# A change to a kernel

A Trainium2 kernel in Tile for eight cores. Each change is traced through the code before it is run; then its result is given, and at the end why.

## The inputs

From the reference program:

~~~python
kernel_name = 'mk_conv_preact_d1_conv_nchw256_61aab5'
_drawn_inputs = setup_float32
def setup_float32(seed: int = 0):
    np.random.seed(seed)
    _w = jnp.asarray
    def _rec_inputs():
        import jax
        import jax.numpy as jnp
        _gk = jax.random.key(0)
        x = -0.0002928 + 1 * jax.random.normal(jax.random.fold_in(_gk, 1), (4, 256, 64, 64), jnp.float32)
        return x
    x = _rec_inputs()
    def _L0_conv_setup():
        import jax, jax.numpy as jnp
        import numpy as np
        B, C, H, W = (4, 256, 64, 64)
        CQ = C // 4
        key = jax.random.key(0)
        k1, k2, k3, k4, k5 = jax.random.split(key, 5)
        x = jax.random.normal(k1, (B, C, H, W), dtype=jnp.float32)
        Wq = jax.random.normal(k2, (CQ, C), dtype=jnp.float32) * (1.0 / np.sqrt(C))
        Wk = jax.random.normal(k3, (CQ, C), dtype=jnp.float32) * (1.0 / np.sqrt(C))
        Wv = jax.random.normal(k4, (C, C), dtype=jnp.float32) * (1.0 / np.sqrt(C))
        gamma = jax.random.normal(k5, (1,), dtype=jnp.float32)
        return {'x': x, 'Wq': Wq, 'Wk': Wk, 'Wv': Wv, 'gamma': gamma}
    _L0_conv_all = _L0_conv_setup()
    _L0_conv_in = {k: v for k, v in _L0_conv_all.items() if k in ('Wq', 'Wk', 'Wv', 'gamma', )}
    del _L0_conv_all
    return {
        "x": x,
        "L0_conv_Wq": _L0_conv_in["Wq"],
        "L0_conv_Wk": _L0_conv_in["Wk"],
        "L0_conv_Wv": _L0_conv_in["Wv"],
        "L0_conv_gamma": _L0_conv_in["gamma"],
    }
def setup_float32(seed=0):
    import zlib
    import numpy as np
    out = dict(_drawn_inputs(seed))
    spreads = {}
    factors = {}
    for name, (base, spread) in spreads.items():
        noise = np.random.default_rng([zlib.crc32(name.encode()), seed]).standard_normal(out[name].shape)
        drawn = base * np.exp(spread * noise) if base else spread * noise
        out[name] = jnp.asarray(drawn.astype(out[name].dtype))
    for name, factor in factors.items():
        out[name] = (out[name] * factor).astype(out[name].dtype)
    return out
def setup_inputs():
    return {k: jnp.asarray(v).astype(jnp.bfloat16) for k, v in setup_float32(0).items()}
~~~

## The kernel

This version passes the check below.

~~~python
import concourse.bass as bass
from concourse import mybir
from concourse.libnrt import PhysicalAddress, get_dma_mask_from_physical, logical_to_physical_core_id
from concourse.kernels.custom_comms.mesh import tile_mesh_allgather_device
from concourse.masks import make_identity
BF16 = mybir.dt.bfloat16
F32 = mybir.dt.float32
ACTF = mybir.ActivationFunctionType
ALU = mybir.AluOpType
ET = mybir.EngineType
C, N, CQ, HALF, W = 256, 4096, 64, 2048, 256
NCH = N // 128
NBLK = HALF // W
NQ = NCH // 4
SHIFT = -30.0
NBN = 4
GROUP = [list(range(8))]
DSCALE, DLIMIT = 2.0 ** -40, 2.0 ** 60
def input_shard_spec():
    return {"x": (("core_a", "core_b"), None, None, None)}
def kernel(tc, ins, outs):
    nc = tc.nc
    x = ins["x"]
    out = outs[0]
    xf = x.rearrange("o (k p) h w -> (o p) k (h w)", p=128)
    outv = out.rearrange("b (k p) h w -> b p k (h w)", p=128)
    pid = nc.sync.partition_id()
    with (
        tc.sbuf_pool(name="big", bufs=1) as big,
        tc.sbuf_pool(name="pp", bufs=3) as ppool,
        tc.sbuf_pool(name="work", bufs=2) as work,
        tc.psum_pool(name="ps", bufs=1) as ps,
    ):
        recv = [big.tile([128, 7, 2, W], BF16, name=f"recv{b}") for b in range(NBLK - 1)]
        outt = [big.tile([128, 2, W], BF16, name=f"outt{b}") for b in range(NBLK - 1)]
        recl = [big.tile([128, 7, W], BF16, name=f"recl{t}") for t in range(2)]
        outl = [big.tile([128, W], BF16, name=f"outl{t}") for t in range(2)]
        xs = big.tile([128, 2, N], BF16, name="xs")
        tres = big.tile([128, 2, HALF], F32, name="tres")
        xT = big.tile([128, NCH, 2, 130], BF16, name="xT")
        f2 = big.tile([128, NCH // 2, 128], BF16, name="f2")
        g2 = big.tile([128, HALF], BF16, name="g2")
        wqk = big.tile([128, C], BF16, name="wqk")
        wv = big.tile([128, 2, C], BF16, name="wv")
        w32 = big.tile([128, 2, 4, CQ], BF16, name="w32")
        wb = big.tile([128, 2, 4, CQ], BF16, name="wb")
        wvb = big.tile([128, 2, C], BF16, name="wvb")
        ident = big.tile([128, 128], BF16, name="ident")
        ones = big.tile([128, 512], BF16, name="ones")
        bd = big.tile([128, 16, 8], F32, name="bd")
        gam = big.tile([128, 1], BF16, name="gam")
        junk = [big.tile([128, 128], F32, name=f"junk{k}") for k in range(2)]
        st = big.tile([128, 2, NBN, 6], F32, name="st")
        mv = big.tile([128, 2, 2], F32, name="mv")
        e2b = big.tile([128, 2, 2], F32, name="e2b")
        nb = big.tile([128, 2], F32, name="nb")
        chk = big.tile([128, NBLK], F32, name="chk")
        okj = big.tile([128, NBLK], F32, name="okj")
        okc = big.tile([128, 1], F32, name="okc")
        every = big.tile([128, 8, 1], F32, name="every")
        ones32 = big.tile([128, 1], F32, name="ones32")
        fsum = big.tile([1, 1], F32, name="fsum")
        bad = big.tile([1, 1], mybir.dt.int32, name="bad")
        e2 = big.tile([128, 2, 2], F32, name="e2")
        gsb = big.tile([128, 2, 2], F32, name="gsb")
        m2 = big.tile([128, 2], F32, name="m2")
        vg = big.tile([128, 2], F32, name="vg")
        a = big.tile([128, 2], F32, name="a")
        ga = big.tile([128, 2], F32, name="ga")
        a1 = big.tile([128, 2], F32, name="a1")
        bb = big.tile([128, 2], F32, name="bb")
        nm = big.tile([128, 2, 3], BF16, name="nm")
        nhalf = big.tile([128, 2], F32, name="nhalf")
        bias = big.tile([128, 2, 3], F32, name="bias")
        gbias = big.tile([128, 1], F32, name="gbias")
        cst = big.tile([128, 2], F32, name="cst")
        moff = nc.sync.snap((pid % 2) * HALF)
        ooff = nc.sync.snap(HALF - (pid % 2) * HALF)
        nc.scalar.dma_start(out=wqk[0:CQ, :], in_=ins["L0_conv_Wq"][:, :])
        nc.scalar.dma_start(out=wqk[CQ:128, :], in_=ins["L0_conv_Wk"][:, :])
        for q in range(8):
            off = (moff if q < 4 else ooff) + (q % 4) * 512
            nc.sync.dma_start(out=xs[:, :, q * 512:(q + 1) * 512], in_=xf[:, :, bass.ds(off, 512)])
        nc.sync.dma_start(out=wv[:], in_=ins["L0_conv_Wv"].rearrange("(t p) c -> p t c", p=128))
        nc.sync.dma_start(out=gam[:], in_=ins["L0_conv_gamma"].rearrange("(o g) -> o g", o=1).to_broadcast([128, 1]))
        nc.vector.memset(ones[:], 1.0)
        make_identity(nc, ident[:])
        nc.vector.memset(xT[:, :, :, 128:129], 1.0)
        nc.gpsimd.memset(bd[:], 1.0 / (8 * N))
        nc.gpsimd.affine_select(out=bd[:], in_=bd[:], compare_op=ALU.is_ge, fill=0.0, base=0,
                                pattern=[[-8, 16], [0, 8]], channel_multiplier=1)
        nc.gpsimd.affine_select(out=bd[:], in_=bd[:], compare_op=ALU.is_ge, fill=0.0, base=7,
                                pattern=[[8, 16], [0, 8]], channel_multiplier=-1)
        nc.gpsimd.memset(nhalf[:], -0.5)
        nc.gpsimd.memset(ones32[:], 1.0)
        with tc.manual_schedule(engines={ET.PE, ET.Activation, ET.DVE}):
            wu = ps.tile([128, 512], F32, name="wu", offset=7 * 2048)
            def warm(n):
                for i in range(n):
                    nc.tensor.matmul(wu[:], ones[:, 0:128], ones[:], start=True, stop=True)
            warm(5)
            tw = ps.tile([128, 2, 128], BF16, name="tw", offset=6 * 2048)
            for k in range(2):
                nc.tensor.transpose(tw[:, k, :], wqk[:, k * 128:(k + 1) * 128], ident[:])
            for k in range(2):
                nc.scalar.copy(w32[:, k, :, :].rearrange("p (h d) c -> p h d c", d=2),
                               tw[:, k, :].rearrange("p (h o c) -> p h o c", h=2, o=1).to_broadcast([128, 2, 2, CQ]))
            G = [ps.tile([128, 129], F32, name=f"G{k}", offset=(4 + k) * 2048) for k in range(2)]
            def gram(q):
                for i in range(4):
                    for k in range(2):
                        ch = 4 * q + i
                        nc.tensor.matmul(G[k][:], xT[:, ch, k, 0:128], xT[:, ch, k, 0:129],
                                         start=(ch == 4 * NBN), stop=(ch == NCH - 1))
            def transposes(q, bank):
                tx = ps.tile([128, 4, 2, 128], BF16, name=f"tx{q}", offset=bank * 2048)
                for i in range(4):
                    for k in range(2):
                        ch = 4 * q + i
                        nc.tensor.transpose(tx[:, i, k, :], xs[:, k, ch * 128:(ch + 1) * 128], ident[:])
                return tx
            def xt_evac(q, tx, i0, i1, eng):
                (nc.scalar.copy if eng == "a" else nc.vector.tensor_copy)(xT[:, 4 * q + i0:4 * q + i1, :, 0:128], tx[:, i0:i1, :, :])
            def stats(q):
                for k in range(2):
                    nc.vector.bn_stats(st[:, k, q, :], xs[:, k, q * 512:(q + 1) * 512])
            tx0 = transposes(0, 0)
            xt_evac(0, tx0, 0, 4, "a")
            stats(0)
            tx1 = transposes(1, 1)
            xt_evac(1, tx1, 0, 4, "a")
            stats(1)
            tx2 = transposes(2, 2)
            xt_evac(2, tx2, 0, 4, "a")
            stats(2)
            stats(3)
            tx4 = transposes(4, 3)
            xt_evac(4, tx4, 0, 4, "a")
            tx5 = transposes(5, 0)
            xt_evac(5, tx5, 0, 4, "v")
            tx6 = transposes(6, 1)
            gram(4)
            xt_evac(6, tx6, 0, 2, "a")
            xt_evac(6, tx6, 2, 4, "v")
            tx7 = transposes(7, 2)
            xt_evac(7, tx7, 0, 2, "a")
            xt_evac(7, tx7, 2, 4, "v")
            gram(5)
            cnt = 512.0 * NBN
            for k in range(2):
                nc.vector.bn_aggr(mv[:, k, :], st[:, k, :, :])
            nc.vector.tensor_mul(e2b[:, :, 1], mv[:, :, 0], mv[:, :, 0])
            nc.vector.tensor_scalar(e2b[:, :, 0], mv[:, :, 0], cnt, None, ALU.mult)
            nc.vector.tensor_add(e2b[:, :, 1], e2b[:, :, 1], mv[:, :, 1])
            nc.vector.tensor_scalar(nb[:], mv[:, :, 0], -cnt / N, None, ALU.mult)
            nc.vector.tensor_scalar(e2b[:, :, 1], e2b[:, :, 1], cnt, None, ALU.mult)
            gram(6)
            gram(7)
            gs = ps.tile([128, 2, 2], F32, name="gs", offset=6 * 2048)
            tx3 = transposes(3, 3)
            nc.tensor.matmul(gs[:], bd[:].rearrange("p g e -> p (g e)"), e2b[:], start=True, stop=False)
            xt_evac(3, tx3, 0, 4, "a")
            for k in range(2):
                nc.vector.scalar_tensor_tensor(junk[k][:], G[k][:, 0:128], 1.0, ident[:], ALU.mult, ALU.mult, accum_out=e2[:, k, 1:2])
                nc.vector.tensor_copy(e2[:, k, 0:1], G[k][:, 128:129])
            nc.tensor.matmul(gs[:], bd[:].rearrange("p g e -> p (g e)"), e2[:], start=False, stop=True)
            warm(7)
            nc.vector.tensor_copy(gsb[:], gs[:])
            nc.vector.tensor_mul(m2[:], gsb[:, :, 0], gsb[:, :, 0])
            nc.vector.scalar_tensor_tensor(vg[:], gsb[:, :, 1], 1e-5, m2[:], ALU.add, ALU.subtract)
            nc.gpsimd.tensor_tensor(a[:], vg[:], nhalf[:], ALU.pow)
            mg = gsb[:, :, 0]
            nc.vector.tensor_scalar(nm[:, :, 0], mg, -1.0, None, ALU.mult)
            nc.vector.scalar_tensor_tensor(nm[:, :, 2], e2[:, :, 0], -1.0 / N, nb[:], ALU.mult, ALU.add)
            nc.vector.scalar_tensor_tensor(nm[:, :, 1], mg, -1.0, nm[:, :, 0], ALU.mult, ALU.subtract)
            for h in range(2):
                for k in range(2):
                    nc.vector.tensor_scalar(wb[:, k, 2 * h:2 * h + 2, :], w32[:, k, 2 * h:2 * h + 2, :], a[:, k:k + 1], None, ALU.mult)
            pj_n = [0]
            def pjtile():
                bank = (4, 5, 6, 7, 5, 4, 6, 6, 7, 6)[pj_n[0]]
                pj_n[0] += 1
                return ps.tile([128, 512], F32, name=f"pj{pj_n[0]}", offset=bank * 2048)
            def mm_f(grp, pj=None, r0=0, r1=4):
                pj = pjtile() if pj is None else pj
                xg = [xs[:, k, grp * 1024:(grp + 1) * 1024].rearrange("p (r j c) -> p r j c", j=2, c=128) for k in range(2)]
                for k in range(2):
                    for j in range(2):
                        nc.tensor.matmul(pj[64 * j:64 * j + 64, r0 * 128:r1 * 128], wb[:, k, j, :], xg[k][:, r0:r1, j, :],
                                         start=(k == 0), stop=(k == 1), skip_group_check=True)
                return pj
            def mm_g(grp, pj=None, c0=0, c1=512):
                pj = pjtile() if pj is None else pj
                for k in range(2):
                    for j in range(2):
                        nc.tensor.matmul(pj[64 * j:64 * j + 64, c0:c1], wb[:, k, 2 + j, :], xs[:, k, grp * 512 + c0:grp * 512 + c1],
                                         start=(k == 0), stop=(k == 1), skip_group_check=True)
                return pj
            def mm_bias(w):
                for j in range(2):
                    for k in range(2):
                        nc.tensor.matmul(bp[64 * j:64 * j + 64, w, :], wb[:, k, 2 * w + j, :], nm[:, k, :], start=(k == 0), stop=(k == 1),
                                         skip_group_check=True)
            def evac(dst, src, b, eng):
                if eng == "a":
                    nc.scalar.activation(dst, src, ACTF.Identity, bias=b)
                else:
                    nc.vector.tensor_scalar(dst, src, b, None, ALU.add)
            def f_cols(grp, lo=0, hi=4):
                return f2[:, 4 * grp + lo:4 * grp + hi, :].rearrange("p r c -> p (r c)")
            def proj_f(grp, eng):
                evac(f_cols(grp), mm_f(grp)[:], bias[:, 0, 2:3], eng)
            def proj_g(grp, eng):
                evac(g2[:, grp * 512:(grp + 1) * 512], mm_g(grp)[:], gbias[:], eng)
            bp = ps.tile([128, 2, 3], F32, name="bp", offset=3 * 2048)
            mm_bias(0)
            pf = mm_f(0, r1=2)
            nc.vector.tensor_copy(bias[:, 0, :], bp[:, 0, :])
            mm_bias(1)
            pg = mm_g(0, c1=W)
            nc.vector.tensor_copy(bias[:, 1, :], bp[:, 1, :])
            nc.vector.tensor_add(gbias[:], bias[:, 1, 0:1], bias[:, 1, 1:2])
            evac(f_cols(0, 0, 2), pf[:, 0:256], bias[:, 0, 2:3], "a")
            evac(g2[:, 0:W], pg[:, 0:W], gbias[:], "v")
            pf1 = mm_f(0, pjtile(), r0=2)
            evac(f_cols(0, 2, 4), pf1[:, 256:512], bias[:, 0, 2:3], "a")
            pf2 = mm_f(1)
            def vconst1():
                tv = ps.tile([128, 2, 2, 128], BF16, name="tv", offset=7 * 2048)
                for k in range(2):
                    for t in range(2):
                        nc.tensor.transpose(tv[:, k, t, :], wv[:, t, k * 128:(k + 1) * 128], ident[:])
                nc.vector.tensor_scalar(ga[:], a[:], gam[:, 0:1], None, ALU.mult)
                nc.vector.tensor_scalar(a1[:], a[:], 1.0, None, ALU.add)
                nc.vector.scalar_tensor_tensor(bb[:], mg, -1.0, a[:], ALU.mult, ALU.mult)
                for k in range(2):
                    nc.vector.tensor_scalar(wvb[:, k, :], tv[:, k, :, :].rearrange("p t c -> p (t c)"), ga[:, k:k + 1], None, ALU.mult)
            def vconst2():
                cp = ps.tile([128, 2, 2], F32, name="cp", offset=6 * 2048)
                for t in range(2):
                    for k in range(2):
                        nc.tensor.matmul(cp[:, t, :], wvb[:, k, t * 128:(t + 1) * 128], nm[:, k, 0:2], start=(k == 0), stop=(k == 1))
                nc.vector.tensor_add(cst[:], cp[:, :, 0], bb[:])
                nc.vector.tensor_add(cst[:], cp[:, :, 1], cst[:])
                for k in range(2):
                    nc.gpsimd.tensor_scalar(tres[:, k, :], xs[:, k, 0:HALF], a1[:, k:k + 1], cst[:, k:k + 1], ALU.mult, ALU.add)
            steps = [(b, q) for b in range(NBLK) for q in range(NQ)]
            ptile = {}
            accs = {}
            tree = {}
            def scores(s):
                b, q = steps[s]
                S = ps.tile([128, 2, 2, W], F32, name=f"S{s}", offset=(s % 2) * 4096)
                for i in range(2):
                    for j in range(2):
                        ch = 4 * q + 2 * i + j
                        nc.tensor.matmul(S[:, j, i, :], f2[64 * j:64 * j + 64, ch // 2, :],
                                         g2[64 * j:64 * j + 64, b * W:(b + 1) * W], start=True, stop=True)
                if s % 2 == 0:
                    ptile[s // 2] = ppool.tile([128, 2, 2, 2, W], BF16, name="P")
                nc.scalar.activation(ptile[s // 2][:, s % 2, :, :, :], S[:], ACTF.Exp, bias=SHIFT)
            def sums(s):
                b, q = steps[s]
                if q % 2 == 0 or (b == NBLK - 1 and q == NQ - 1):
                    return
                P = ptile[s // 2]
                u = work.tile([128, 2, 2, W], BF16, name="u1")
                nc.vector.tensor_add(u[:], P[:, 0, :, :, :], P[:, 1, :, :, :])
                if q % 4 == 1:
                    tree[1] = u
                else:
                    u2 = work.tile([128, 2, 2, W], BF16, name="u2")
                    nc.vector.tensor_add(u2[:], tree[1][:], u[:])
                    if q == 3:
                        tree[2] = u2
                    else:
                        tree[("u4", b)] = fold(tree[2], u2)
            def fold(p, r):
                u3 = work.tile([128, 2, 2, W], BF16, name="u3")
                nc.vector.tensor_add(u3[:], p[:], r[:])
                u4 = work.tile([128, 2, W], BF16, name="u4")
                nc.vector.tensor_add(u4[:], u3[:, 0, :, :], u3[:, 1, :, :])
                u5 = work.tile([128, W], BF16, name="u5")
                nc.vector.tensor_add(u5[:], u4[:, 0, :], u4[:, 1, :])
                return u5
            def pv(s):
                b, q = steps[s]
                if q == 0:
                    accs[b] = [ps.tile([128, 2, W], F32, name=f"acc{b}_{j}", offset=(4 + 2 * (b % 2) + j) * 2048)
                               for j in range(2)]
                P = ptile[s // 2]
                for jj in range(2):
                    for i in range(2):
                        ch = 4 * q + 2 * i + jj
                        for k in range(2):
                            for j in range(2):
                                nc.tensor.matmul(accs[b][j][:, k, :], xT[64 * j:64 * j + 64, ch, k, 0:128],
                                                 P[64 * j:64 * j + 64, s % 2, jj, i, :],
                                                 start=(ch == 0 and k == 0), stop=(ch == NCH - 1), skip_group_check=True)
            def check(b, d, rd):
                j = work.tile([128, W], F32, name="cj")
                nc.vector.scalar_tensor_tensor(j[:, 0:d.shape[1]], d, DSCALE, rd, ALU.mult, ALU.add, accum_out=chk[:, b:b + 1])
            def epilogue1(b):
                ysb = work.tile([128, 2, W], F32, name="ysb")
                nc.scalar.copy(ysb[:], accs[b][1][:])
                y = work.tile([128, 2, W], BF16, name="y")
                nc.vector.tensor_add(y[:], accs[b][0][:], ysb[:])
                return y
            def epilogue2(b, y):
                base = 4 + 2 * (b % 2)
                u4 = tree[("u4", b)]
                rep = ps.tile([128, W], F32, name=f"rep{b}", offset=base * 2048)
                nc.tensor.matmul(rep[:], ones[:, 0:128], u4[:], start=True, stop=True)
                o = ps.tile([128, 2, W], F32, name=f"o{b}", offset=(base + 1) * 2048)
                for t in range(2):
                    for k in range(2):
                        nc.tensor.matmul(o[:, t, :], wvb[:, k, t * 128:(t + 1) * 128], y[:, k, :],
                                         start=(k == 0), stop=(k == 1))
                rd = work.tile([128, 1, W], F32, name="rd")
                nc.vector.reciprocal(rd[:, 0, :], rep[:])
                check(b, rep[:], rd[:, 0, :])
                om = work.tile([128, 2, W], F32, name="om")
                nc.vector.tensor_tensor(om[:], o[:], rd[:].to_broadcast([128, 2, W]), ALU.mult)
                nc.vector.tensor_add(outt[b][:], om[:], tres[:, :, b * W:(b + 1) * W])
            def last_denominator(b):
                P = ptile[(len(steps) - 1) // 2]
                parts = [u[:, jj, i, :] for u in (tree[2], tree[1], P[:, 0], P[:, 1]) for jj in range(2) for i in range(2)]
                dT = ps.tile([128, 2], F32, name="dT", offset=4 * 2048)
                for mt in range(2):
                    for n, p in enumerate(parts):
                        nc.tensor.matmul(dT[:, mt:mt + 1], p[:, mt * 128:(mt + 1) * 128], ones[:, 0:1],
                                         start=(n == 0), stop=(n == len(parts) - 1))
                rd = work.tile([128, 2], F32, name="rdT")
                nc.vector.reciprocal(rd[:], dT[:])
                check(b, dT[:], rd[:])
                nc.vector.tensor_scalar(okj[:], chk[:], DLIMIT, None, ALU.is_lt, ALU.add, accum_out=okc[:])
                dhi = work.tile([128, 2], BF16, name="dhi")
                nc.vector.tensor_copy(dhi[:], rd[:])
                dlo = work.tile([128, 2], F32, name="dlo")
                nc.vector.tensor_sub(dlo[:], rd[:], dhi[:])
                diag = work.tile([128, 2, 2, 128], BF16, name="diag")
                for mt in range(2):
                    nc.vector.tensor_scalar(diag[:, 0, mt, :], ident[:], rd[:, mt:mt + 1], None, ALU.mult)
                    nc.vector.tensor_scalar(diag[:, 1, mt, :], ident[:], dlo[:, mt:mt + 1], None, ALU.mult)
                return diag
            def last_epilogue(b, diag):
                y = work.tile([128, 2, W], BF16, name="y")
                ysb = work.tile([128, 2, W], F32, name="ysb")
                o = [ps.tile([128, W], F32, name=f"ol{t}", offset=t * 2048) for t in range(2)]
                rr = ps.tile([128, 2, 128], F32, name="rr", offset=5 * 2048)
                for h in range(2):
                    nc.tensor.matmul(rr[:], ones[:, 0:128], diag[:, h, :, :], start=(h == 0), stop=(h == 1))
                for k in range(2):
                    nc.scalar.copy(ysb[:, k, :], accs[b][1][:, k, :])
                    nc.vector.tensor_add(y[:, k, :], accs[b][0][:, k, :], ysb[:, k, :])
                rd = work.tile([128, W], F32, name="rdl")
                nc.scalar.copy(rd[:], rr[:].rearrange("p t m -> p (t m)"))
                for k in range(2):
                    for t in range(2):
                        nc.tensor.matmul(o[t][:], wvb[:, k, t * 128:(t + 1) * 128], y[:, k, :], start=(k == 0), stop=(k == 1))
                for t in range(2):
                    om = work.tile([128, W], F32, name="oml")
                    nc.vector.tensor_tensor(om[:], o[t][:], rd[:], ALU.mult)
                    nc.vector.tensor_add(outl[t][:], om[:], tres[:, t, b * W:(b + 1) * W])
            pend = {}
            ns = len(steps)
            scores(0)
            scores(1)
            evac(f_cols(1), pf2[:], bias[:, 0, 2:3], "v")
            pg = mm_g(0, pjtile(), c0=W)
            evac(g2[:, W:512], pg[:, W:512], gbias[:], "v")
            proj_f(2, "v")
            proj_f(3, "v")
            issued = 2
            for s in range(ns):
                b, q = steps[s]
                while issued < min(s + 3, ns):
                    scores(issued)
                    issued += 1
                sums(s)
                if s == ns - 1:
                    rd_last = last_denominator(b)
                pv(s)
                if b == 0 and q == 3:
                    vconst1()
                    proj_g(1, "v")
                if b == 0 and q == 5:
                    vconst2()
                    proj_g(2, "v")
                    proj_g(3, "v")
                if b > 0 and q == 2:
                    epilogue2(b - 1, pend[b - 1])
                if q == NQ - 1 and b < NBLK - 1:
                    pend[b] = epilogue1(b)
            last_epilogue(NBLK - 1, rd_last)
        pieces = [(recv[b][:], outt[b][:], lambda r, b=b: recv[b][:, r, :, :], (0, 1), b) for b in range(NBLK - 1)]
        pieces += [(recl[t][:], outl[t][:], lambda r, t=t: recl[t][:, r, :], (t,), NBLK - 1) for t in range(2)]
        with tc.collective(replica_groups=GROUP, sems=len(pieces) + 1,
                           shared_outs=[p[0] for p in pieces] + [every[:]]) as cc:
            def gather(part, first):
                for arm in tc.SwitchCoreId([ET.Pool, ET.SP], n=256):
                    par = arm.node_id_4 & 1
                    rank = arm.logical % 8
                    base = arm.logical - rank
                    tgt = logical_to_physical_core_id(base, par, trn_type="TRN2")
                    pa = PhysicalAddress.from_phys(tgt)
                    if not rank and first:
                        cc.wait_entry_barrier(synchronizes=[p[0] for p in pieces])
                    def own_store(src, kk, b):
                        cols = slice(b * W, (b + 1) * W)
                        own = outv[0, :, :, cols] if len(kk) == 2 else outv[0, :, kk[0], cols]
                        nc.sync.dma_start(out=own, in_=src)
                    if not rank and not first:
                        for i in part:
                            own_store(pieces[i][1], pieces[i][3], pieces[i][4])
                    for i in part:
                        rall, src, slot, kk, b = pieces[i]
                        if rank:
                            mask = get_dma_mask_from_physical(int(arm) % 128, tgt)
                            cc.remote_dma(slot(rank - 1), src, remote_sem=cc.sems[i],
                                          pid=pa.pnc, routing_id=arm.pa.rid, dma_engine_mask=mask)
                            continue
                        tot = 0
                        for r in range(1, 8):
                            sp = logical_to_physical_core_id(base + r, par, trn_type="TRN2")
                            tot += bin(get_dma_mask_from_physical(sp, tgt)).count("1")
                        if first:
                            own_store(src, kk, b)
                        cc.wait_inc(cc.sems[i], tot, acquire=[rall])
                        for k in kk:
                            got = rall[:, :, k, :] if len(kk) == 2 else rall
                            for h in (1, 0):
                                m0 = h * HALF + b * W
                                nc.sync.dma_start(out=outv[1 - h:4, :, k, m0:m0 + W].rearrange("b p m -> p b m"),
                                                  in_=got[:, 1 - h::2, :])
            gather(range(0, NBLK - 1), True)
            inc = cc.remote_dma_broadcast_einops(every[:], okc[:], remote_sem=cc.sems[len(pieces)], repeat="R p f -> S p R f")
            gather(range(NBLK - 1, NBLK + 1), False)
            cc.wait_inc(cc.sems[len(pieces)], inc, acquire=[every[:]])
        fl = ps.tile([1, 8], F32, name="fl", offset=3 * 2048)
        nc.tensor.matmul(fl[:], ones32[:], every[:].rearrange("p r f -> p (r f)"), start=True, stop=True)
        nc.vector.tensor_reduce(fsum[:], fl[:], mybir.AxisListType.X, ALU.add)
        nc.vector.tensor_scalar(bad[:], fsum[:], 8.0 * 128 * NBLK - 0.5, None, ALU.is_lt)
        any_bad = nc.values_load(bad[0:1, 0:1], min_val=0, max_val=1)
        with tc.If(any_bad > 0):
            with tc.sbuf_pool(name="slow", bufs=1) as slow:
                for b in range(NBLK):
                    cols = slice(b * W, (b + 1) * W)
                    neg = slow.tile([128, 2, 2, 128], BF16, name="neg")
                    for mt in range(2):
                        mx = slow.tile([128, 8], F32, name="mx")
                        for grp in range(4):
                            for j in range(2):
                                ST = ps.tile([128, 512], F32, name=f"ST{grp}{j}{mt}{b}", offset=(grp % 2 * 2 + j) * 2048)
                                nc.tensor.matmul(ST[:], g2[64 * j:64 * j + 64, b * W + mt * 128:b * W + (mt + 1) * 128],
                                                 f2[64 * j:64 * j + 64, 4 * grp:4 * grp + 4, :].rearrange("p r c -> p (r c)"),
                                                 start=True, stop=True)
                                nc.vector.tensor_reduce(mx[:, 2 * grp + j:2 * grp + j + 1], ST[:], mybir.AxisListType.X, ALU.max)
                        top = slow.tile([128, 1], F32, name="top")
                        nc.vector.tensor_reduce(top[:], mx[:], mybir.AxisListType.X, ALU.max)
                        thi = slow.tile([128, 1], BF16, name="thi")
                        nc.vector.tensor_scalar(thi[:], top[:], -1.0, None, ALU.mult)
                        nhi = slow.tile([128, 1], F32, name="nhi")
                        nc.vector.tensor_copy(nhi[:], thi[:])
                        nlo = slow.tile([128, 1], F32, name="nlo")
                        nc.vector.scalar_tensor_tensor(nlo[:], top[:], -1.0, nhi[:], ALU.mult, ALU.subtract)
                        nc.vector.tensor_scalar(neg[:, 0, mt, :], ident[:], nhi[:], None, ALU.mult)
                        nc.vector.tensor_scalar(neg[:, 1, mt, :], ident[:], nlo[:], None, ALU.mult)
                    ya = [ps.tile([128, W], F32, name=f"ya{k}{b}", offset=(4 + k) * 2048) for k in range(2)]
                    da = ps.tile([128, W], F32, name=f"da{b}", offset=6 * 2048)
                    for ch in range(NCH):
                        j = ch % 2
                        first, last = ch == 0, ch == NCH - 1
                        S = ps.tile([128, W], F32, name=f"Sx{ch}{b}", offset=(ch % 4) * 2048)
                        nc.tensor.matmul(S[:], f2[64 * j:64 * j + 64, ch // 2, :], g2[64 * j:64 * j + 64, cols], start=True, stop=False)
                        for h in range(2):
                            nc.tensor.matmul(S[:], ones[:, 0:128], neg[:, h, :, :], start=False, stop=(h == 1))
                        P = slow.tile([128, W], BF16, name=f"Px{ch % 2}")
                        nc.scalar.activation(P[:], S[:], ACTF.Exp)
                        for k in range(2):
                            nc.tensor.matmul(ya[k][:], xT[:, ch, k, 0:128], P[:], start=first, stop=last)
                        nc.tensor.matmul(da[:], ones[:, 0:128], P[:], start=first, stop=last)
                    y = slow.tile([128, 2, W], BF16, name="yx")
                    for k in range(2):
                        nc.vector.tensor_copy(y[:, k, :], ya[k][:])
                    rd = slow.tile([128, 1, W], F32, name="rdx")
                    nc.vector.reciprocal(rd[:, 0, :], da[:])
                    o = ps.tile([128, 2, W], F32, name=f"ox{b}", offset=7 * 2048)
                    for t in range(2):
                        for k in range(2):
                            nc.tensor.matmul(o[:, t, :], wvb[:, k, t * 128:(t + 1) * 128], y[:, k, :], start=(k == 0), stop=(k == 1))
                    om = slow.tile([128, 2, W], F32, name="omx")
                    nc.vector.tensor_tensor(om[:], o[:], rd[:].to_broadcast([128, 2, W]), ALU.mult)
                    ob = slow.tile([128, 2 * W], BF16, name="ob")
                    nc.vector.tensor_add(ob[:].rearrange("p (k m) -> p k m", k=2), om[:], tres[:, :, cols])
                    got = slow.tile([128, 8, 2 * W], BF16, name="gotx")
                    tile_mesh_allgather_device(tc, got[:], ob[:], "R p f -> S p R f", replica_groups=GROUP)
                    for r in range(8):
                        m0 = (r % 2) * HALF + b * W
                        nc.sync.dma_start(out=outv[r // 2, :, :, m0:m0 + W],
                                          in_=got[:, r, :].rearrange("p (k m) -> p k m", k=2))
~~~

## The check

Each version is built for the chip and then run in the instruction-level simulator with its race detector on. The run must end, and the outputs must be finite and agree with the reference within bounds. A version can fail by a data race, a semaphore race, a deadlock, NaN or inf, wrong values, a read of memory that it has not written, or a refusal by the build. The simulator fills memory that was never written with NaN and refuses most reads of bytes that still belong to an earlier tile. Tile gives a tile its slot at its first write; tiles of one tag take their slots in the order in which the code first writes them, while other ready work may be reordered; a deadlock over slots is found when the kernel is built.

## Change 1, to the kernel above

~~~diff
--- before.py
+++ after.py
@@ -24,7 +24,6 @@
     out = outs[0]
     xf = x.rearrange("o (k p) h w -> (o p) k (h w)", p=128)
     outv = out.rearrange("b (k p) h w -> b p k (h w)", p=128)
-    pid = nc.sync.partition_id()
     with (
         tc.sbuf_pool(name="big", bufs=1) as big,
         tc.sbuf_pool(name="pp", bufs=3) as ppool,
@@ -36,10 +35,13 @@
         recl = [big.tile([128, 7, W], BF16, name=f"recl{t}") for t in range(2)]
         outl = [big.tile([128, W], BF16, name=f"outl{t}") for t in range(2)]
         xs = big.tile([128, 2, N], BF16, name="xs")
+        xm = big.tile([128, 2, HALF], BF16, name="xm")
         tres = big.tile([128, 2, HALF], F32, name="tres")
         xT = big.tile([128, NCH, 2, 130], BF16, name="xT")
         f2 = big.tile([128, NCH // 2, 128], BF16, name="f2")
-        g2 = big.tile([128, HALF], BF16, name="g2")
+        g2 = big.tile([128, 512], BF16, name="g2")
+        gt = [big.tile([128, W], BF16, name=f"gt{i}") for i in range(3)]
+        gx = [big.tile([128, W], BF16, name=f"gx{i}") for i in range(3)]
         wqk = big.tile([128, C], BF16, name="wqk")
         wv = big.tile([128, 2, C], BF16, name="wv")
         w32 = big.tile([128, 2, 4, CQ], BF16, name="w32")
@@ -74,15 +76,17 @@
         bias = big.tile([128, 2, 3], F32, name="bias")
         gbias = big.tile([128, 1], F32, name="gbias")
         cst = big.tile([128, 2], F32, name="cst")
+        for q in range(8):
+            nc.sync.dma_start(out=xs[:, :, q * 512:(q + 1) * 512], in_=xf[:, :, q * 512:(q + 1) * 512])
+            if q == 1:
+                nc.scalar.dma_start(out=wqk[0:CQ, :], in_=ins["L0_conv_Wq"][:, :])
+                nc.scalar.dma_start(out=wqk[CQ:128, :], in_=ins["L0_conv_Wk"][:, :])
+        pid = nc.sync.partition_id()
         moff = nc.sync.snap((pid % 2) * HALF)
-        ooff = nc.sync.snap(HALF - (pid % 2) * HALF)
-        nc.scalar.dma_start(out=wqk[0:CQ, :], in_=ins["L0_conv_Wq"][:, :])
-        nc.scalar.dma_start(out=wqk[CQ:128, :], in_=ins["L0_conv_Wk"][:, :])
-        for q in range(8):
-            off = (moff if q < 4 else ooff) + (q % 4) * 512
-            nc.sync.dma_start(out=xs[:, :, q * 512:(q + 1) * 512], in_=xf[:, :, bass.ds(off, 512)])
+        nc.sync.dma_start(out=xm[:, :, 0:512], in_=xf[:, :, bass.ds(moff, 512)])
         nc.sync.dma_start(out=wv[:], in_=ins["L0_conv_Wv"].rearrange("(t p) c -> p t c", p=128))
         nc.sync.dma_start(out=gam[:], in_=ins["L0_conv_gamma"].rearrange("(o g) -> o g", o=1).to_broadcast([128, 1]))
+        nc.sync.dma_start(out=xm[:, :, 512:HALF], in_=xf[:, :, bass.ds(moff + 512, HALF - 512)])
         nc.vector.memset(ones[:], 1.0)
         make_identity(nc, ident[:])
         nc.vector.memset(xT[:, :, :, 128:129], 1.0)
@@ -94,58 +98,61 @@
         nc.gpsimd.memset(nhalf[:], -0.5)
         nc.gpsimd.memset(ones32[:], 1.0)
         with tc.manual_schedule(engines={ET.PE, ET.Activation, ET.DVE}):
-            wu = ps.tile([128, 512], F32, name="wu", offset=7 * 2048)
+            wu_n = [0]
             def warm(n):
+                wu_n[0] += 1
+                wu = ps.tile([128, 512], F32, name=f"wu{wu_n[0]}", offset=7 * 2048)
                 for i in range(n):
                     nc.tensor.matmul(wu[:], ones[:, 0:128], ones[:], start=True, stop=True)
             warm(5)
+            G = [ps.tile([128, 129], F32, name=f"G{k}", offset=(4 + k) * 2048) for k in range(2)]
+            def gram(q):
+                for i in range(4):
+                    for k in range(2):
+                        ch = 4 * q + i
+                        nc.tensor.matmul(G[k][:], xT[:, ch, k, 0:128], xT[:, ch, k, 0:129],
+                                         start=(ch == 4 * NBN), stop=(ch == NCH - 1))
+            def transposes(q, bank):
+                tx = ps.tile([128, 4, 2, 128], BF16, name=f"tx{q}", offset=bank * 2048)
+                for i in range(4):
+                    for k in range(2):
+                        ch = 4 * q + i
+                        nc.tensor.transpose(tx[:, i, k, :], xs[:, k, ch * 128:(ch + 1) * 128], ident[:])
+                return tx
+            def xt_evac(q, tx, i0, i1, eng):
+                (nc.scalar.copy if eng == "a" else nc.vector.tensor_copy)(xT[:, 4 * q + i0:4 * q + i1, :, 0:128], tx[:, i0:i1, :, :])
+            def stats(q):
+                for k in range(2):
+                    nc.vector.bn_stats(st[:, k, q, :], xs[:, k, q * 512:(q + 1) * 512])
+            def halves(q, b0, b1):
+                tx = [ps.tile([128, 2, 2, 128], BF16, name=f"tx{q}_{h}", offset=bk * 2048) for h, bk in enumerate((b0, b1))]
+                for i in range(4):
+                    for k in range(2):
+                        ch = 4 * q + i
+                        nc.tensor.transpose(tx[i // 2][:, i % 2, k, :], xs[:, k, ch * 128:(ch + 1) * 128], ident[:])
+                nc.scalar.copy(xT[:, 4 * q:4 * q + 2, :, 0:128], tx[0][:])
+                nc.vector.tensor_copy(xT[:, 4 * q + 2:4 * q + 4, :, 0:128], tx[1][:])
+            for q in range(NBN):
+                stats(q)
+            tx0 = transposes(0, 0)
+            xt_evac(0, tx0, 0, 4, "a")
+            tx1 = transposes(1, 1)
+            xt_evac(1, tx1, 0, 4, "a")
+            tx2 = transposes(2, 2)
             tw = ps.tile([128, 2, 128], BF16, name="tw", offset=6 * 2048)
             for k in range(2):
                 nc.tensor.transpose(tw[:, k, :], wqk[:, k * 128:(k + 1) * 128], ident[:])
             for k in range(2):
                 nc.scalar.copy(w32[:, k, :, :].rearrange("p (h d) c -> p h d c", d=2),
                                tw[:, k, :].rearrange("p (h o c) -> p h o c", h=2, o=1).to_broadcast([128, 2, 2, CQ]))
-            G = [ps.tile([128, 129], F32, name=f"G{k}", offset=(4 + k) * 2048) for k in range(2)]
-            def gram(q):
-                for i in range(4):
-                    for k in range(2):
-                        ch = 4 * q + i
-                        nc.tensor.matmul(G[k][:], xT[:, ch, k, 0:128], xT[:, ch, k, 0:129],
-                                         start=(ch == 4 * NBN), stop=(ch == NCH - 1))
-            def transposes(q, bank):
-                tx = ps.tile([128, 4, 2, 128], BF16, name=f"tx{q}", offset=bank * 2048)
-                for i in range(4):
-                    for k in range(2):
-                        ch = 4 * q + i
-                        nc.tensor.transpose(tx[:, i, k, :], xs[:, k, ch * 128:(ch + 1) * 128], ident[:])
-                return tx
-            def xt_evac(q, tx, i0, i1, eng):
-                (nc.scalar.copy if eng == "a" else nc.vector.tensor_copy)(xT[:, 4 * q + i0:4 * q + i1, :, 0:128], tx[:, i0:i1, :, :])
-            def stats(q):
-                for k in range(2):
-                    nc.vector.bn_stats(st[:, k, q, :], xs[:, k, q * 512:(q + 1) * 512])
-            tx0 = transposes(0, 0)
-            xt_evac(0, tx0, 0, 4, "a")
-            stats(0)
-            tx1 = transposes(1, 1)
-            xt_evac(1, tx1, 0, 4, "a")
-            stats(1)
-            tx2 = transposes(2, 2)
-            xt_evac(2, tx2, 0, 4, "a")
-            stats(2)
-            stats(3)
-            tx4 = transposes(4, 3)
+            tx3 = transposes(3, 3)
+            tx4 = transposes(4, 7)
             xt_evac(4, tx4, 0, 4, "a")
             tx5 = transposes(5, 0)
-            xt_evac(5, tx5, 0, 4, "v")
-            tx6 = transposes(6, 1)
+            xt_evac(5, tx5, 0, 4, "a")
+            halves(6, 1, 6)
             gram(4)
-            xt_evac(6, tx6, 0, 2, "a")
-            xt_evac(6, tx6, 2, 4, "v")
-            tx7 = transposes(7, 2)
-            xt_evac(7, tx7, 0, 2, "a")
-            xt_evac(7, tx7, 2, 4, "v")
-            gram(5)
+            halves(7, 0, 7)
             cnt = 512.0 * NBN
             for k in range(2):
                 nc.vector.bn_aggr(mv[:, k, :], st[:, k, :, :])
@@ -154,11 +161,13 @@
             nc.vector.tensor_add(e2b[:, :, 1], e2b[:, :, 1], mv[:, :, 1])
             nc.vector.tensor_scalar(nb[:], mv[:, :, 0], -cnt / N, None, ALU.mult)
             nc.vector.tensor_scalar(e2b[:, :, 1], e2b[:, :, 1], cnt, None, ALU.mult)
+            gram(5)
             gram(6)
             gram(7)
             gs = ps.tile([128, 2, 2], F32, name="gs", offset=6 * 2048)
-            tx3 = transposes(3, 3)
             nc.tensor.matmul(gs[:], bd[:].rearrange("p g e -> p (g e)"), e2b[:], start=True, stop=False)
+            warm(1)
+            xt_evac(2, tx2, 0, 4, "a")
             xt_evac(3, tx3, 0, 4, "a")
             for k in range(2):
                 nc.vector.scalar_tensor_tensor(junk[k][:], G[k][:, 0:128], 1.0, ident[:], ALU.mult, ALU.mult, accum_out=e2[:, k, 1:2])
@@ -189,13 +198,26 @@
                         nc.tensor.matmul(pj[64 * j:64 * j + 64, r0 * 128:r1 * 128], wb[:, k, j, :], xg[k][:, r0:r1, j, :],
                                          start=(k == 0), stop=(k == 1), skip_group_check=True)
                 return pj
-            def mm_g(grp, pj=None, c0=0, c1=512):
-                pj = pjtile() if pj is None else pj
+            def mm_g(c0, c1, pj):
                 for k in range(2):
                     for j in range(2):
-                        nc.tensor.matmul(pj[64 * j:64 * j + 64, c0:c1], wb[:, k, 2 + j, :], xs[:, k, grp * 512 + c0:grp * 512 + c1],
+                        nc.tensor.matmul(pj[64 * j:64 * j + 64, c0:c1], wb[:, k, 2 + j, :], xm[:, k, c0:c1],
                                          start=(k == 0), stop=(k == 1), skip_group_check=True)
-                return pj
+            def proj_g(i):
+                pj = pjtile()
+                for k in range(2):
+                    for j in range(2):
+                        c0 = (2 * i + 2 + j) * W
+                        nc.tensor.matmul(pj[64 * j:64 * j + 64, 0:W], wb[:, k, 2 + j, :], xm[:, k, c0:c0 + W],
+                                         start=(k == 0), stop=(k == 1), skip_group_check=True)
+                evac(gt[i][:], pj[:, 0:W], gbias[:], "v")
+                for j in range(2):
+                    nc.sync.dma_start(out=gx[i][64 * j:64 * j + 64, :], in_=gt[i][64 - 64 * j:128 - 64 * j, :])
+            def g_cols(j, b, c0=0, c1=W):
+                if b < 2:
+                    return g2[64 * j:64 * j + 64, b * W + c0:b * W + c1]
+                src = gt if b % 2 == j else gx
+                return src[b // 2 - 1][64 * j:64 * j + 64, c0:c1]
             def mm_bias(w):
                 for j in range(2):
                     for k in range(2):
@@ -210,14 +232,13 @@
                 return f2[:, 4 * grp + lo:4 * grp + hi, :].rearrange("p r c -> p (r c)")
             def proj_f(grp, eng):
                 evac(f_cols(grp), mm_f(grp)[:], bias[:, 0, 2:3], eng)
-            def proj_g(grp, eng):
-                evac(g2[:, grp * 512:(grp + 1) * 512], mm_g(grp)[:], gbias[:], eng)
             bp = ps.tile([128, 2, 3], F32, name="bp", offset=3 * 2048)
             mm_bias(0)
             pf = mm_f(0, r1=2)
             nc.vector.tensor_copy(bias[:, 0, :], bp[:, 0, :])
             mm_bias(1)
-            pg = mm_g(0, c1=W)
+            pg = pjtile()
+            mm_g(0, W, pg)
             nc.vector.tensor_copy(bias[:, 1, :], bp[:, 1, :])
             nc.vector.tensor_add(gbias[:], bias[:, 1, 0:1], bias[:, 1, 1:2])
             evac(f_cols(0, 0, 2), pf[:, 0:256], bias[:, 0, 2:3], "a")
@@ -243,7 +264,7 @@
                 nc.vector.tensor_add(cst[:], cp[:, :, 0], bb[:])
                 nc.vector.tensor_add(cst[:], cp[:, :, 1], cst[:])
                 for k in range(2):
-                    nc.gpsimd.tensor_scalar(tres[:, k, :], xs[:, k, 0:HALF], a1[:, k:k + 1], cst[:, k:k + 1], ALU.mult, ALU.add)
+                    nc.gpsimd.tensor_scalar(tres[:, k, :], xm[:, k, :], a1[:, k:k + 1], cst[:, k:k + 1], ALU.mult, ALU.add)
             steps = [(b, q) for b in range(NBLK) for q in range(NQ)]
             ptile = {}
             accs = {}
@@ -255,7 +276,7 @@
                     for j in range(2):
                         ch = 4 * q + 2 * i + j
                         nc.tensor.matmul(S[:, j, i, :], f2[64 * j:64 * j + 64, ch // 2, :],
-                                         g2[64 * j:64 * j + 64, b * W:(b + 1) * W], start=True, stop=True)
+                                         g_cols(j, b), start=True, stop=True)
                 if s % 2 == 0:
                     ptile[s // 2] = ppool.tile([128, 2, 2, 2, W], BF16, name="P")
                 nc.scalar.activation(ptile[s // 2][:, s % 2, :, :, :], S[:], ACTF.Exp, bias=SHIFT)
@@ -344,20 +365,19 @@
                     nc.vector.tensor_scalar(diag[:, 1, mt, :], ident[:], dlo[:, mt:mt + 1], None, ALU.mult)
                 return diag
             def last_epilogue(b, diag):
-                y = work.tile([128, 2, W], BF16, name="y")
-                ysb = work.tile([128, 2, W], F32, name="ysb")
+                yj = [work.tile([128, 2, W], BF16, name=f"yl{j}") for j in range(2)]
                 o = [ps.tile([128, W], F32, name=f"ol{t}", offset=t * 2048) for t in range(2)]
                 rr = ps.tile([128, 2, 128], F32, name="rr", offset=5 * 2048)
                 for h in range(2):
                     nc.tensor.matmul(rr[:], ones[:, 0:128], diag[:, h, :, :], start=(h == 0), stop=(h == 1))
                 for k in range(2):
-                    nc.scalar.copy(ysb[:, k, :], accs[b][1][:, k, :])
-                    nc.vector.tensor_add(y[:, k, :], accs[b][0][:, k, :], ysb[:, k, :])
+                    nc.vector.tensor_copy(yj[0][:, k, :], accs[b][0][:, k, :])
+                    nc.scalar.copy(yj[1][:, k, :], accs[b][1][:, k, :])
                 rd = work.tile([128, W], F32, name="rdl")
                 nc.scalar.copy(rd[:], rr[:].rearrange("p t m -> p (t m)"))
-                for k in range(2):
-                    for t in range(2):
-                        nc.tensor.matmul(o[t][:], wvb[:, k, t * 128:(t + 1) * 128], y[:, k, :], start=(k == 0), stop=(k == 1))
+                for t in range(2):
+                    for n, (k, j) in enumerate(((0, 0), (0, 1), (1, 1), (1, 0))):
+                        nc.tensor.matmul(o[t][:], wvb[:, k, t * 128:(t + 1) * 128], yj[j][:, k, :], start=(n == 0), stop=(n == 3))
                 for t in range(2):
                     om = work.tile([128, W], F32, name="oml")
                     nc.vector.tensor_tensor(om[:], o[t][:], rd[:], ALU.mult)
@@ -367,7 +387,8 @@
             scores(0)
             scores(1)
             evac(f_cols(1), pf2[:], bias[:, 0, 2:3], "v")
-            pg = mm_g(0, pjtile(), c0=W)
+            pg = pjtile()
+            mm_g(W, 512, pg)
             evac(g2[:, W:512], pg[:, W:512], gbias[:], "v")
             proj_f(2, "v")
             proj_f(3, "v")
@@ -383,11 +404,11 @@
                 pv(s)
                 if b == 0 and q == 3:
                     vconst1()
-                    proj_g(1, "v")
+                    proj_g(0)
                 if b == 0 and q == 5:
                     vconst2()
-                    proj_g(2, "v")
-                    proj_g(3, "v")
+                    proj_g(1)
+                    proj_g(2)
                 if b > 0 and q == 2:
                     epilogue2(b - 1, pend[b - 1])
                 if q == NQ - 1 and b < NBLK - 1:
@@ -452,7 +473,7 @@
                         for grp in range(4):
                             for j in range(2):
                                 ST = ps.tile([128, 512], F32, name=f"ST{grp}{j}{mt}{b}", offset=(grp % 2 * 2 + j) * 2048)
-                                nc.tensor.matmul(ST[:], g2[64 * j:64 * j + 64, b * W + mt * 128:b * W + (mt + 1) * 128],
+                                nc.tensor.matmul(ST[:], g_cols(j, b, mt * 128, (mt + 1) * 128),
                                                  f2[64 * j:64 * j + 64, 4 * grp:4 * grp + 4, :].rearrange("p r c -> p (r c)"),
                                                  start=True, stop=True)
                                 nc.vector.tensor_reduce(mx[:, 2 * grp + j:2 * grp + j + 1], ST[:], mybir.AxisListType.X, ALU.max)
@@ -472,7 +493,7 @@
                         j = ch % 2
                         first, last = ch == 0, ch == NCH - 1
                         S = ps.tile([128, W], F32, name=f"Sx{ch}{b}", offset=(ch % 4) * 2048)
-                        nc.tensor.matmul(S[:], f2[64 * j:64 * j + 64, ch // 2, :], g2[64 * j:64 * j + 64, cols], start=True, stop=False)
+                        nc.tensor.matmul(S[:], f2[64 * j:64 * j + 64, ch // 2, :], g_cols(j, b), start=True, stop=False)
                         for h in range(2):
                             nc.tensor.matmul(S[:], ones[:, 0:128], neg[:, h, :, :], start=False, stop=(h == 1))
                         P = slow.tile([128, W], BF16, name=f"Px{ch % 2}")
~~~

### Trace

1. The hunks in order.
 - `pid` moves below the x loads. `xs` is now loaded in natural order with static offsets, and `wqk` is loaded on the scalar queue at q == 1.
 - New `xm` [128,2,2048] holds the core's own half. `g2` shrinks to 512 columns, and `gt`/`gx` (three each, [128,256]) are added.
 - `wu` becomes one tile per `warm` call in bank 7. `tw` moves after tx2. tx3 is made early in bank 3, tx4 goes to bank 7, and `halves` uses banks 1/6 and 0/7. tx2 and tx3 are evacuated late.
 - `mm_g` reads `xm`. The new `proj_g(i)` makes two blocks, one per partition half, and swaps halves by DMA into `gx`. `g_cols` selects the source.
 - `tres` reads `xm`. `last_epilogue` drops the sum and runs four matmuls per t. The slow path uses `g_cols`.

2. Space growth per partition: xm 2*2048*2 = 8192 B; g2 drops 4096 to 1024; gt and gx add 6*512 = 3072; yl0 and yl1 add 2 tags * 2 bufs * 1024 = 4096. Net is 12288 B.
 Big before: recv 3*7168 = 21504; outt 3*1024 = 3072; recl 2*3584 = 7168; outl 1024; xs 16384; tres 16384; xT 32*260*2 = 16640; f2 4096; g2 4096; weights wqk 512, wv 1024, w32 1024, wb 1024, wvb 1024; ident 256; ones 1024; bd 512; junk 1024; smalls under 1 KiB. About 98.5 KiB.
 pp is 3*4096 = 12288. Work is 2*(u1 2048, u2 2048, u3 2048, u4 1024, u5 512, cj 1024, ysb 2048, y 1024, rd 1024, om 2048, diag 1024, rdl 1024, oml 1024, smalls), about 36 KiB. The sum is near 147 KiB, and the growth gives about 159 KiB; slow adds about 22 KiB. This stays well under the roughly 208 KiB that the Trainium skill's SBUF page calls usable.

3. Does natural order keep `xT`, `f2` and the score chunks consistent? `f2` comes from `xs` through `mm_f`, and `xT` from `xs` through `transposes` and `halves`; both use chunk ch of the same array. Softmax sums over all keys, so the order is free. Queries come from `xm` at moff, the own half. `tres` takes xm[:, :, 0:2048], and the output stores use the rank's half. Statistics cover xs 0..2047 by `bn_stats` and 2048..4095 by `gram`. All N positions are counted once.

4. Load coverage of `xm`: 0:512 and 512:2048, with moff+512+1536 at most 4096. `mm_g` reads 0:256 and 256:512; `proj_g` i = 0 reads c0 = 512, 768; i = 2 reads 1536, 1792. All are written.
 The dynamic slice with a snapped register has the form `bass.ds(moff + 512, HALF - 512)`, as the former loop used `off` plus a constant.

5. `wqk` still lands before `tw` by tracked dependency. The scalar DMAs stand before the manual block, hence likely ahead of its ACT work. `memset` on `ones` precedes `warm`.

6. PSUM banks in the transposes phase: wu1 bank 7, tx0 0, tx1 1, tx2 2, tw 6, tx3 3, tx4 7, tx5 0, tx6_0 1, tx6_1 6, G 4 and 5, tx7_0 0, tx7_1 7, gs 6, wu2 7, wu3 7, bp 3, pj per list.
 Each new owner waits for the release of the previous one. tx5 in 0 waits for xt_evac(0) on ACT, issued earlier. tx6_0 in bank 1 waits for xt_evac(1), and tx6_1 in 6 waits for the two w32 copies. tx7_0 in 0 waits for xt_evac(5), and tx7_1 in 7 waits for xt_evac(4). All precede in code order.
 Bytes: a whole tx is 4*2*128*2 = 2048, one bank; a half is 1024.

7. Could manual order form a cycle? ACT order: evac 0, evac 1, w32 copies, evac 4, evac 5, halves 6, halves 7, evac 2, evac 3. PE order: warm, tx0, tx1, tx2, tw, tx3, tx4, tx5, tx6, gram4, tx7, gram5, 6, 7, gs, warm(1), second gs matmul, warm(7). Halves 7's copies need only tx7. gram(6) reads the chunks that ACT and DVE copy in halves 6. DVE order: stats 0..3, half 6, half 7, bn_aggr and the rest, then e2. Every edge points backward in issue order.
 gs takes bank 6 after the DVE copy of tx6_1. wu2 takes bank 7 after the DVE copy of tx7_1. wu2 is never read, and wu3 replaces it on the same engine, just as wu1's last matmul precedes tx4's transposes. TensorE writes land in issue order by the PSUM page.

8. Does `warm(1)` between the two gs matmuls disturb the gs accumulation? Its start clears bits in bank 7 only; gs is in bank 6. The group survives.
 G: start at ch == 16, and chunks run 16..31 in order across gram 4..7. tx7 transposes in between touch banks 0 and 7, not 4 and 5.

9. tx2 (bank 2) and tx3 (bank 3) are held until late ACT copies. bp in bank 3 comes after tx3's evacuation. S tiles: S0 uses offset 0, banks 0-1; S1 uses 4096, banks 2-3. S1 must wait for tx2 and bp, whose readers precede it in code.

10. The pj sequence (4,5,6,7,5,4,6,6,7,6): mm_f(0) first takes 4, pg 5, pf1 6, pf2 7, pg second 5, proj_f(2) 4, proj_f(3) 6, proj_g(0) 6, proj_g(1) 7, proj_g(2) 6: ten calls, ten entries.
 acc0 takes banks 4 and 5 at pv(0), after the proj_f(2) evacuation and the second pg. tv takes 7 after pf2 is evacuated; cp takes 6 after proj_g(0). proj_g(1) takes 7 after tv, and proj_g(2) takes 6 after proj_g(1), with cp read by then. acc1 takes 6, 7 at b = 1, q = 0.
 For the second pg, mm_g(W, 512) writes columns 256..511 of all 128 partitions and the evacuation reads exactly those.

11. `proj_g` layout: j = 0 writes partitions 0..63 with block 2i+2 from wb slot 2, and j = 1 writes 64..127 with block 2i+3 from wb slot 3. w32 holds [h, d] with both d copies equal, so slots 2 and 3 are the same Wk·a. `gbias` has both partition halves equal, since the bias matmuls with j 0 and 1 use equal slots. Thus gt[i] holds block 2i+2 low and 2i+3 high. Moving the c0 blocks between j does not change the accumulation: quadrants 0-1 and 2-3 are separate, k = 0 starts, k = 1 stops.

12. The swap: gx[i][0:64] = gt[i][64:128] and gx[i][64:128] = gt[i][0:64]. `g_cols(j, b)`: b = 2, j = 0 gives gt[0] low, block 2; b = 2, j = 1 gives gx[0] high, which is gt low, block 2. b = 3, j = 1: gt[0] high, block 3; j = 0: gx low, block 3. Index b // 2 - 1 needs NBLK at most 8: HALF/W = 8, so b = 7 uses 2.
 This corrects step 2, where NBLK was taken as 4.

13. Space again with NBLK = 8: recv 7*7168 = 50176 and outt 7*1024 = 7168, adding 32768 to the big pool. The total becomes about 159 + 32 = 191 KiB, with slow on top. Slow: neg 1024, mx, top, thi, nhi, nlo five padded small ones, Px0/Px1 1024, yx 1024, rdx 1024, omx 2048, ob 1024, gotx 8192: about 15.5 KiB. The total, near 206 KiB, needs bytes.
 Big after: 50176 + 7168 + 7168 + 1024 = 65536; xs 16384, xm 8192, tres 16384, xT 16640, f2 4096 = 61696; g2, gt, gx 4096; wqk 512, wv, w32, wb, wvb 4096; ident 256, ones 1024, bd 512, gam 32, junk 1024 = 7456; st 2*4*6*4 = 192; mv 32, e2b 32, nb 32, chk, okj 64, okc 32, every 32, ones32, fsum, bad 96, e2, gsb 64, m2, vg, a, ga, a1, bb 192, nm 32, nhalf 32, bias 32, gbias 32, cst 32 = 896. Sum 139680.
 pp 12288. Work per buf: u1, u2, u3 6144; u4 1024; u5 512; cj 1024; ysb 2048; y 1024; rd 1024; om 2048; rdT, dhi, dlo 96; diag 1024; yl 2048; rdl, oml 2048 = 20064; twice is 40128. Sum 192096. Slow 1024 + 160 + 1024 + 1024 + 1024 + 2048 + 1024 + 8192 = 15520, giving 207616. The skill's page says about 208 KiB, so about 5,200 B remain; the allgather helper's own tiles, if any, are left out.

14. `gx` DMAs on SP: the swap waits on the DVE evacuation, and later block 2 scores wait on it by tracked dependency. SP's earlier instructions are loads only, and outputs come later, so no cycle.
 proj_g(0) at b = 0, q = 3 runs with scores issued at most step 5, so block 2 (step 16) comes after the writer.

15. `last_epilogue`: yj in BF16, four matmuls cover (k, j) once each. y0 and y1 are rounded apart; the error is of bf16 size. ol0, ol1 are in separate banks 0, 1, formerly S; rr is in bank 5. accs[7] sits in 6, 7; DVE reads bank 6, ACT bank 7. The `y` tag is still used by epilogue1, with no last extra tile.

16. The riskiest access is `gx` in block 2 and above, closed by the two swap DMAs of `proj_g`. Numerics, PSUM owners and order hold; the space total is tight but under the stated limit. The forecast is a pass, with the slow-path space as the remaining doubt.

Verdict before the run: it passes the check (chance of passing: 77 in 100).

### Result

The version passed the check.

## Why change 1 passed

A near version deadlocked:

~~~text
concourse.bass_interp.DeadlockException: Deadlock detected!
Tile tx4_259 (needed by I-260, InstMatmult from kernel.py::118) is waiting for a slot of tag 'offset=14336 bytes=2048 bufs=1 align_bytes=32' of pool 'ps' (bufs=1); all of that tag's slots are held by wu_200.
If the tiles on a line above must be live at the same time, raise bufs= for their tag or give some of them another tag.
If tiles on the same bytes must be live at the same time, give one of them other bytes, for example with offset= or a larger ring window.
Core 0, ins I-261, InstMatmult from kernel.py::118 deadlocked waiting for instruction I-260, InstMatmult from kernel.py::118 to start in instruction I-261
[cut]
~~~

From that version to this one:

~~~diff
--- before.py
+++ after.py
@@ -99,6 +99,8 @@
         nc.gpsimd.memset(ones32[:], 1.0)
         with tc.manual_schedule(engines={ET.PE, ET.Activation, ET.DVE}):
-            wu = ps.tile([128, 512], F32, name="wu", offset=7 * 2048)
+            wu_n = [0]
             def warm(n):
+                wu_n[0] += 1
+                wu = ps.tile([128, 512], F32, name=f"wu{wu_n[0]}", offset=7 * 2048)
                 for i in range(n):
                     nc.tensor.matmul(wu[:], ones[:, 0:128], ones[:], start=True, stop=True)
~~~

Bank 7 is where this version could most easily have broken. Its first owners in PE order are the first `warm(5)`, `tx4 = transposes(4, 7)`, the second half tile of `halves(7, 0, 7)`, `warm(1)`, `warm(7)`, and later the fourth `pjtile()`.

The line that keeps it right is `wu = ps.tile([128, 512], F32, name=f"wu{wu_n[0]}", offset=7 * 2048)` inside `warm`. Each call gets its own tile, so the first can be released after its fifth matmul and `tx4` gets the slot.

The near version had one `wu` for all three calls. Its last accessor is the last matmul of `warm(7)`, which the manual PE order places after `tx4`'s transposes. `tx4` waits for `wu`, and `wu` waits for a later instruction on the same engine. The message reports the first of these waits, and the PE order in the code gives the second: `tx4_259`, tag `offset=14336`, "all of that tag's slots are held by wu_200"; 14336 is 7 * 2048.

The starting kernel also had a single `wu`, but `tx4` used bank 3 there and nothing else claimed bank 7 before `pf2`, after `warm(7)`. The deciding rule comes from the code and the message: in a fixed issue order, a tile's slot cannot go to a second tile whose first write precedes the first tile's last use.

On a chip. No chip run of this version is shown, and a pass in the simulator leaves that open.

The trace in hindsight. The forecast was right. Steps 6 and 7 decided it, listing wu1, wu2 and wu3 as separate owners of bank 7 with edges pointing backward; they did not say what a single `wu` would do.

Step 2 is false in "recv 3*7168 = 21504": `NBLK` is 8, so seven tiles, 50176 B, as steps 12 and 13 correct. Its "outt 3*1024 = 3072" has the same fault: seven tiles make 7168 B. Its "About 98.5 KiB" is false as well: the listed terms make 97792 B plus under 1 KiB, at most 96.5 KiB. The 147 and 159 KiB that follow leave out the four further tiles of each; the 191 and 206 KiB in step 13 are each about 3 KiB too high. "Well under" does not hold either, with the little over 5 KiB that the corrected count leaves. Its "slow adds about 22 KiB" is also false: the listed tiles make 15520 B.

Step 13 is false in "= 896": its listed small tiles add up to 928, so big is 139712, the total 207648, and about 5,200 B remain.

The allgather helper's own tiles rested on left-out lines. The build settles the space doubt; the pass settles the rounding in step 15 for these inputs.

To carry over. When a change moves another tile into a PSUM bank held by a tile that is reused later in a manual schedule, compare the old tile's last use with the new tile's first write in engine order, and check that each separate use has its own tile.
